# A change to a kernel

A Trainium2 kernel in raw Bass. Each change is traced through the code before it is run; then its result is given, and at the end why.

## The inputs

The reference program's inputs, by name, type and shape:

~~~text
L0_attn_x: float32 [2, 2048, 256]
L0_attn_rms_w: float32 [256]
L0_attn_Wf_w: float32 [256, 256]
L0_attn_Wf_b: float32 [256]
L0_attn_Wzg_w: float32 [256, 256]
L0_attn_Wz_w: float32 [256, 256]
L0_attn_Wga_w: float32 [256, 256]
L0_attn_Wgb_w: float32 [256, 256]
L0_attn_Wout_w: float32 [256, 256]
L0_attn_Wout_b: float32 [256]
L0_ffn_Wr: float32 [256, 4]
L0_ffn_br: float32 [4]
L0_ffn_Wg: float32 [4, 256, 1024]
L0_ffn_Wu: float32 [4, 256, 1024]
L0_ffn_Wd: float32 [4, 1024, 256]
L1_attn_W_in: float32 [1024, 256]
L1_attn_conv_w: float32 [512, 4]
L1_attn_conv_b: float32 [512]
L1_attn_W_x: float32 [160, 512]
L1_attn_W_dt: float32 [512, 128]
L1_attn_b_dt: float32 [512]
L1_attn_A_log: float32 [512, 16]
L1_attn_D: float32 [512]
L1_attn_W_out: float32 [256, 512]
L1_attn_b_out: float32 [256]
L1_ffn_weight: float32 [256, 256]
L1_ffn_bias: float32 [256]
~~~

## The kernel

This version passes the check below. Parts that the changes do not touch are left out, as marked.

~~~python
from contextlib import ExitStack
import concourse.bass as bass
from concourse import mybir
P = 128
B, T, D = 2, 2048, 256
KB = D // P
TILES = B * T // P
TPC = 4
CH = TPC * P
CPB = T // CH
CHUNKS = B * CPB
TPB = T // P
S0 = 256
SB = S0 // P
NE, FF = 4, 1024
FB = FF // P
HALF = FF // 2
SLOTS = TILES + NE - 1
ROWS = SLOTS + 1
FILL = 3
WIDE = D + 2
TOKENS = B * T
XG_BUFS = 8
BW_TILE = 3
POST_BUFS = 4
DI, DS, DR, KC = 512, 16, 128, 4
DB = DI // P
# ... lines 28 to 35 left out
U32 = mybir.dt.uint32
ALU = mybir.AluOpType
ACT = mybir.ActivationFunctionType
AX_X = mybir.AxisListType.X
# ... lines 40 to 42 left out
DBU_BUFS = 3
DA_BUFS = 8
X_STEPS = DB + 2
SOFT_STEPS = 2 * DB
AHEAD = 3
POOL_SPREADS = (4, 7, 10, 11)
# ... lines 49 to 80 left out
BANK_OF = {"X0": 0, "X1": 1, "X2": 0, "X3": 1, "G0": 0, "G1": 1, "DT": 0, "DL0": 0, "DL1": 0, "DL2": 0, "DL3": 0,
           "BT": 0, "DUT0": 0, "DUT1": 0, "DUT2": 0, "DUT3": 0, "XN0": 0, "XN1": 0, "YF0": 1, "YF1": 0, "YF2": 1,
           "YF3": 1, "BC": 1, "OUT0": 1, "OUT1": 1, "Z0": 1, "Z1": 1, "Z2": 1, "Z3": 1}
SUMS_AT = [[] for _ in range(UNITS)]
for n in (*range(DS - 3, DS), *range(DS - 3)):
    for d in range(DB):
        back = n >= DS - 3
        at = SUM_AT[n, d] if (n, d) in SUM_AT else DB * (n + 3) + d
        SUMS_AT[at].append((int(back), n, d))
CLAIMED = {"DT": PE_DT[0], "BC": PE_BC[0], "BT": PE_BT}
for h in range(2):
    CLAIMED[f"G{h}"], CLAIMED[f"OUT{h}"], CLAIMED[f"XN{h}"] = PE_G[2 * h], PE_OUT[TPC * h], PE_XN[h]
for d in range(DB):
    CLAIMED[f"X{d}"], CLAIMED[f"Z{d}"], CLAIMED[f"DL{d}"] = PE_X[KB * d], PE_Z[KB * d], PE_DL[d]
    CLAIMED[f"DUT{d}"], CLAIMED[f"YF{d}"] = PE_DUT[d], PE_YF[d]
JOBS = ("X0", "X1", "X2", "X3", "G0", "G1", "DT", "DL0", "DL1", "DL2", "DL3", "YF0", "YF1", "YF2", "YF3", "BC", "OUT0",
# ... lines 97 to 103 stand in the diff
        return tuple(FIRST_CLAIMS) if turn == -1 else ("XN0", "XN1")
    needs = {"G": turn < CHUNKS, "Y": 1 <= turn < CHUNKS, "O": 1 <= turn < CHUNKS, "XN": turn < CHUNKS - 2}
    return [name for name in CLAIMS if needs.get(name.rstrip("0123"), needs.get(name[0], turn < CHUNKS - 1))]
PLACE = {}
count = [0] * 8
# ... lines 109 to 113 left out
def build(nc, a, out):
    with ExitStack() as ctx:
        def sem(name):
            return ctx.enter_context(nc.semaphore(name))
# ... lines 118 to 120 left out
        c_rows = nc.dram_tensor("c_rows", (CHUNKS, DS, CH), F32).ap()
# ... lines 122 to 126 left out
        one = sb(ctx, "one", [P, 1])
# ... lines 128 to 134 left out
        cols1 = sb(ctx, "cols1", [P, DB, KC + 3])
        negA = sb(ctx, "negA", [P, DB, DS])
        dest_u = sb(ctx, "dest_u", [P, TILES], U32)
        top_w = sb(ctx, "top_w", [P, TILES])
        idx4 = sb(ctx, "idx4", [P, TPC], U32)
        neg_half = sb(ctx, "neg_half", [P, TILES])
        l0 = ExitStack()
        x_sb = sb(l0, "x_sb", [P, TILES, D])
# ... lines 143 to 152 left out
        mean0 = sb(l0, "mean0", [P, TILES])
        var0 = sb(l0, "var0", [P, TILES])
        tmp0 = sb(l0, "tmp0", [P, 4, TILES])
        rstd0 = sb(l0, "rstd0", [P, TILES])
        rr0 = sb(l0, "rr0", [P, TILES])
        rt = sb(l0, "rt", [P, 8, TILES, NE])
        rs = sb(l0, "rs", [P, 8, TILES])
        eidf = sb(l0, "eidf", [1, SLOTS + 1, NE])
        eid = sb(l0, "eid", [1, SLOTS + 1], I32)
        xn_st = sb(l0, "xn_st", [P, TPC, WIDE])
        id_u = sb(l0, "id_u", [P, TILES], U32)
# ... lines 164 to 202 left out
        xc = sb(l1, "xc", [P, DB, CH])
        delta = [sb(l1, f"delta{b}", [P, DB, CH]) for b in range(B)]
        duT = [sb(l1, f"duT{b}", [P, TPC, DI]) for b in range(B)]
        bT = [sb(l1, f"bT{b}", [P, TPC, DS]) for b in range(B)]
# ... lines 207 to 216 left out
        dbuT = [sb(l1, f"dbuT{i}", [P, TPC, DI]) for i in range(DBU_BUFS)]
        dA = sb(l1, "dA", [P, DA_BUFS, CH])
        diag_d = sb(l1, "diag_d", [P, DB, P])
        soft = du = xpad[:, :, KC - 1:]
        tap = y_fin = conv_y
        l1.close()
        bank = [ctx.enter_context(nc.psum_tensor(f"bank{i}", [P, 512], F32)) for i in range(8)]
# ... lines 224 to 251 left out
        st_ready = sem("st_ready")
# ... lines 253 to 260 left out
        mix_ready = sem("mix_ready")
        mix_added = sem("mix_added")
        mix_stored = sem("mix_stored")
        scattered = sem("scattered")
        eid_ready = sem("eid_ready")
# ... lines 266 to 292 left out
        xc_ready = sem("xc_ready")
        z_ready = sem("z_ready")
        skip_added = sem("skip_added")
        soft_step = sem("soft_step")
        soft_ready = sem("soft_ready")
        du_ready = sem("du_ready")
        a_pre = sem("a_pre")
        rstd1_ready = sem("rstd1_ready")
        c_stored = sem("c_stored")
# ... lines 302 to 307 stand in the diff
        carry_done = sem("carry_done")
        hc_ready = sem("hc_ready")
        y_added = sem("y_added")
        y_gated = sem("y_gated")
        out_ready = sem("out_ready")
# ... lines 313 to 321 left out
        def place(turn, name):
            return bank[PLACE[turn, name][0]]
        def wait_full(eng, turn, name):
            number, at = PLACE[turn, name]
            eng.wait_ge(full[number], at + 1)
        def wait_freed(eng, turn, name):
            number, at = PLACE[turn, name]
            eng.wait_ge(freed[number], at + 1)
# ... lines 330 to 336 left out
        def wait_past(eng, semaphore, value):
            if not isinstance(value, int) or value > 0:
                eng.wait_ge(semaphore, value)
        @block.sync
        def _(sp):
# ... lines 342 to 361 left out
            sp.dma_start(x_mix_t[:, :, 0:D], x_sb[:]).then_inc(x_copied, 16)
            def store_mixed(c):
                sp.wait_ge(mix_added, 2 * c + 2)
                sp.dma_start(x_mix_t[:, bass.ds(c * TPC, TPC), D:2 * D], mix_st).then_inc(mix_stored, 16)
            def load_up(j):
                e = sp.value_load(eid[0:1, bass.ds(j, 1)], min_val=0, max_val=NE - 1)
                sp.dma_start(w_gu[j % 2][:].rearrange("p n k f -> p (n k f)"),
                             a["w_gu"][:, bass.ds(e * (2 * KB * FF), 2 * KB * FF)]).then_inc(gu_loaded[j % 2], 16)
            sp.wait_ge(eid_ready, 1)
# ... lines 371 to 376 left out
            sp.wait_ge(scattered, 16 * TILES)
# ... lines 378 to 398 left out
            def load_xn(c):
                if c > 0:
                    wait_full(sp, c - 3, "XN1")
# ... lines 402 to 408 left out
            def store_c(c):
                wait_freed(sp, c - 1, "BC")
                sp.dma_start(c_rows[c:c + 1, :, :], bc_rows[DS:2 * DS, :]).then_inc(c_stored, 16)
            def load_c(q, m):
                sp.wait_ge(c_stored, 16 * q + 16)
                wait_past(sp, hc_ready, DS * q + 2 * m - 2)
# ... lines 415 to 439 left out
        def _(pool):
            pool.memset(empty[:, :, 0:D + 1], 0.0).then_inc(zero_set, 1)
            pool.memset(empty[:, :, D + 1:D + 2].bitcast(U32), TOKENS).then_inc(zero_set, 1)
            pool.memset(neg_half[:], -0.5).then_inc(set_done, 1)
            pool.memset(ones[:], 1.0).then_inc(set_done, 1)
            pool.memset(one[:], 1.0).then_inc(set_done, 1)
# ... lines 446 to 448 left out
            def then(ins):
                steps[0] += 1
                ins.then_inc(split_step, 1)
                pool.wait_ge(split_step, steps[0])
# ... lines 453 to 475 left out
            pool.tensor_tensor(rstd0[:], tmp0[:, 0, :], neg_half[:], ALU.pow).then_inc(rstd_ready, 1)
# ... lines 477 to 480 left out
            with pool.Fori(0, CHUNKS) as c:
                pool.wait_ge(st_ready, c + 1)
                pool.sem_inc(pool_passed, 1)
                for i in range(TPC):
                    pool.indirect_dma_start(
                        sorted_x[:], bass.IndirectOffsetOnAxis(idx4[:, i:i + 1], 0), xn_st[:, i, :], None,
                    ).then_inc(scattered, 16)
            pool.wait_ge(scattered, 16 * TILES)
            def row_id(j):
                return bass.IndirectOffsetOnAxis(xg[:, j % XG_BUFS, D + 1:D + 2].bitcast(U32), 0)
# ... lines 491 to 506 left out
            for j in range(SLOTS + 2):
                if j < SLOTS:
                    fetch(j)
                if 1 <= j <= SLOTS:
                    rstd(j - 1)
                if j >= 2:
                    scatter(j - 2)
# ... lines 514 to 520 stand in the diff
                o_st = g_out[q % B][:, 2 * h:2 * h + 2, :]
                wait_freed(pool, q + 1, f"OUT{h}")
                pool.wait_ge(x1_in, 16 * q + 16)
                pool.tensor_tensor(o_st, o_st, x1[:, 2 * h:2 * h + 2, :], ALU.add).then_inc(out_ready, 1)
# ... lines 525 to 534 stand in the diff
                    pool.wait_ge(scan_done, unit(CHUNKS - 1, DB * (DS - 1) + d + 1))
                    pool.wait_ge(c_loaded[1], 64 * CHUNKS)
                    pool.tensor_tensor(h[:, d, :], h[:, d, :], c_bc[:, STATE_BUFS - 1, :], ALU.mult).then_inc(part_pool, 1)
            for q in range(CHUNKS):
                for n in range(DS):
                    g = DS * q + n
                    h = hst[n % STATE_BUFS]
                    if g == CHUNKS * DS - 1:
# ... lines 543 to 550 left out
                    c = c_bc[:, n % STATE_BUFS, :].unsqueeze(1).broadcast_to([P, DB, CH])
                    pool.tensor_tensor(h[:], h[:], c, ALU.mult).then_inc(hc_ready, 1)
# ... lines 553 to 555 left out
                    if n + SPREAD_LEAD in POOL_SPREADS:
                        spread_du(q, n + SPREAD_LEAD)
                    if q >= 1 and n in POOL_RES:
                        residual(q - 1, POOL_RES.index(n))
            for i in range(TPC):
# ... lines 561 to 563 left out
                pool.tensor_tensor(o_st, o_st, x1[:, i, :], ALU.add).then_inc(tile_done, 1)
        @block.scalar
        def _(act):
# ... lines 567 to 571 left out
            def copy_logits(c, u):
                act.wait_ge(logits_made, c + 1)
                wait_past(act, logits_ready, c - 1)
                act.copy(logitsT[:, u, :], bank[4 + u][0:NE, :]).then_inc(logits_copied, 1)
            turn_inputs(0, 0)
            for c in range(1, CHUNKS):
                turn_inputs(c, c % 2)
                copy_logits(c - 1, (c - 1) % 2)
                if c == CHUNKS // 2:
                    act.wait_ge(ld_w0, 32)
                    act.wait_ge(ld_small, 16 * 4)
                    for k in range(KB):
                        act.activation(w0[:, :, k, :], w0[:, :, k, :], ACT.Copy,
                                       scale=cols0[:, k, 0:1]).then_inc(w0_scaled, 1)
            copy_logits(CHUNKS - 1, (CHUNKS - 1) % 2)
            def mixer(c):
                for s in range(SB):
# ... lines 589 to 591 left out
                    act.activation(f_sb[:, s, :], bank[2 + PROJ_F][:], ACT.Sigmoid,
                                   bias=cols0[:, s, 1:2]).then_inc(sig_ready, 1)
# ... lines 594 to 598 left out
            act.activation(rt[:, 2], rt[:, 1], ACT.Exp).then_inc(exp_ready, 1)
# ... lines 600 to 613 left out
            act.activation(negA[:], negA[:], ACT.Exp).then_inc(a_pre, 1)
            act.wait_ge(a_pre, 1)
            act.mul(negA[:], negA[:], -1.0).then_inc(a_pre, 1)
            def silu_out(j):
# ... lines 618 to 620 left out
                act.activation(ye[:, j % 2, :], bank[7][:, 0:D], ACT.Silu,
                               scale=xg[:, j % XG_BUFS, D:D + 1]).then_inc(ye_ready, 1)
# ... lines 623 to 640 left out
            def x_half(t, d):
                step = X_STEPS * (t + 1) + d
                b = (t + 1) % B
                wait_full(act, t, f"X{d}")
                if d == 0:
                    act.copy(xpad[:, :, 0:KC - 1], halo[b][:]).then_inc(x_padded, 1)
                act.copy(xpad[:, d, KC - 1:], place(t, f"X{d}")[:]).then_inc(x_padded, 1)
                act.wait_ge(x_padded, step + 2)
                act.activation(tap[:, d, :], xpad[:, d, 0:CH], ACT.Copy, scale=cols1[:, d, 0:1]).then_inc(tap_ready, 1)
                if d == DB - 1:
                    act.copy(halo[b][:], xpad[:, :, CH:CH + KC - 1]).then_inc(x_padded, 1)
            def silu_conv(t, d):
                wait_past(act, skip_added, t + 1)
                wait_freed(act, t, f"X{d}")
                act.activation(xc[:, d, :], conv_y[:, d, :], ACT.Silu, bias=cols1[:, d, KC:KC + 1]).then_inc(xc_ready, 1)
# ... lines 656 to 662 left out
            def turn_y(t, d):
                wait_full(act, t, f"YF{d}")
                if d == 0 and t + 1 < CHUNKS:
                    act.wait_ge(xc_ready, DB * (t + 1) + DB)
                is_freed(act.copy(y_fin[:, d, :], place(t, f"YF{d}")[:]), t, f"YF{d}")
            def softplus(t, d):
                M, step = place(t, f"DL{d}"), SOFT_STEPS * (t + 1) + 2 * d
                wait_full(act, t, f"DL{d}")
                act.activation(soft[:, d, :], M[:], ACT.Abs, bias=cols1[:, d, KC + 1:KC + 2]).then_inc(soft_step, 1)
                act.activation(M[:], M[:], ACT.Relu, bias=cols1[:, d, KC + 1:KC + 2])
                act.wait_ge(soft_step, step + 1)
                act.activation(soft[:, d, :], soft[:, d, :], ACT.Exp, scale=-1.0).then_inc(soft_step, 1)
                act.wait_ge(soft_step, step + 2)
                act.activation(soft[:, d, :], soft[:, d, :], ACT.Ln, bias=one[:]).then_inc(soft_ready, 1)
            def turn_du(t, d):
                wait_full(act, t, f"DUT{d}")
                is_freed(act.copy(duT[(t + 1) % B][:, :, d * P:(d + 1) * P],
                                  place(t, f"DUT{d}")[:].rearrange("p (t d) -> p t d", d=P)), t, f"DUT{d}")
            def slot(q, u):
                if q + 1 < CHUNKS:
                    if u in ACT_X:
                        x_half(q, ACT_X.index(u))
                    if u in ACT_SOFT:
                        softplus(q, ACT_SOFT.index(u))
                    if u in ACT_DUT:
                        turn_du(q, ACT_DUT.index(u))
# ... lines 689 to 696 left out
                if q >= 1 and u in ACT_YF:
                    turn_y(q, ACT_YF.index(u))
            def spread_du(q, p):
                n, i = divmod(p, TPC)
                if n in POOL_SPREADS:
# ... lines 702 to 714 stand in the diff
                act.activation(dA[:, at % DA_BUFS, :], delta[q % B][:, d, :], ACT.Exp,
                               scale=negA[:, d, n:n + 1]).then_inc(dA_ready, 1)
            act.wait_ge(scan_set, 3)
            for d in range(DB):
                x_half(-1, d)
# ... lines 720 to 736 stand in the diff
            for i in range(TPC):
                act.wait_ge(tile_turned, i + 1)
                act.copy(y_fin[:, :, i * P:(i + 1) * P],
                         bank[i][:].rearrange("p (d t) -> p d t", t=P)).then_inc(tile_copied, 1)
        @block.vector
        def _(v):
            steps = [0]
            def then(ins):
                steps[0] += 1
                ins.then_inc(v0, 1)
                v.wait_ge(v0, steps[0])
            def tile_sums(c):
                v.wait_ge(ld_x[c], 16)
                for t in range(c * TPC, (c + 1) * TPC):
                    v.bn_stats(st0[:, t:t + 1, :], x_sb[:, t:t + 1, :]).then_inc(tile_stats, 1)
            def statistics(i):
                lo = i * TILES // 2
                part = slice(lo, lo + TILES // 2)
                v.wait_ge(tile_stats, lo + TILES // 2)
                me, qe, mo, qo = (st0[:, part, k] for k in (1, 2, 4, 5))
                mean, var = mean0[:, part], var0[:, part]
                diff, sq = tmp0[:, 2, part], tmp0[:, 3, part]
                then(v.tensor_tensor(mean, me, mo, ALU.add))
                then(v.tensor_scalar(mean, mean, 0.5, None, ALU.mult))
                then(v.tensor_tensor(diff, me, mo, ALU.subtract))
                then(v.scalar_tensor_tensor(diff, diff, 0.25, diff, ALU.mult, ALU.mult))
                then(v.tensor_tensor(sq, qe, qo, ALU.add))
                then(v.scalar_tensor_tensor(var, sq, 1.0 / D, diff, ALU.mult, ALU.add))
                v.tensor_scalar(tmp0[:, 0, part], var, EPS, None, ALU.add)
                v.tensor_scalar(tmp0[:, 1, part], var, 1.0 + EPS, EPS * EPS, ALU.mult, ALU.add).then_inc(stats_ready, 1)
            def scaled_tiles(c, u):
                wait_past(v, xr_turned, KB * (c - 1))
                for i in range(TPC):
                    t = c * TPC + i
                    v.tensor_scalar(scaled_st[u][:, i, 0:D], x_sb[:, t:t + 1, :], mean0[:, t:t + 1],
                                    rr0[:, t:t + 1], ALU.subtract, ALU.mult).then_inc(xr_ready, 1)
# ... lines 773 to 788 left out
            then(v.tensor_tensor(rms, tmp0[:, 1, :], rr0[:], ALU.mult))
            v.wait_ge(rstd_ready, 1)
            then(v.tensor_tensor(rms, rms, rstd0[:], ALU.mult))
            def per_tile(x):
                return x.unsqueeze(2).broadcast_to([P, TILES, NE])
            def per_expert(x):
                return x.unsqueeze(1).broadcast_to([P, TILES, NE])
            br, prio = small[:, 0:NE], small[:, NE:2 * NE]
            steps128 = small[:, 2 * NE:2 * NE + TILES]
            slot_no = small[0:1, 2 * NE + TILES:2 * NE + TILES + SLOTS + 1]
            ids = small[:, 2 * NE + TILES + SLOTS + 1:]
            logits, shift, ex, eq, oh, tot, cum = (rt[:, k] for k in range(7))
            v.wait_ge(ld_small, 16 * 4)
            v.wait_ge(logits_ready, CHUNKS)
            then(v.tensor_tensor(logits, bank[7][:, 0:TILES * NE].rearrange("p (t e) -> p t e", e=NE),
                                 per_tile(rms), ALU.mult))
            then(v.tensor_tensor(logits, logits, per_expert(br), ALU.add))
            then(v.tensor_reduce(rs[:, 0, :], logits, AX_X, ALU.max))
            v.tensor_tensor(shift, logits, per_tile(rs[:, 0, :]), ALU.subtract).then_inc(shifted, 1)
            then(v.tensor_tensor(eq, logits, per_tile(rs[:, 0, :]), ALU.is_equal))
            then(v.tensor_tensor(eq, eq, per_expert(prio), ALU.mult))
            then(v.tensor_reduce(rs[:, 1, :], eq, AX_X, ALU.max))
            v.tensor_tensor(oh, eq, per_tile(rs[:, 1, :]), ALU.is_equal).then_inc(onehot_ready, 1)
            v.wait_ge(exp_ready, 1)
            then(v.tensor_reduce(rs[:, 2, :], ex, AX_X, ALU.add))
            then(v.reciprocal(top_w[:], rs[:, 2, :]))
            v.wait_ge(ranks_ready, 1)
            rank_ps = bank[7][:, TILES * NE:2 * TILES * NE].rearrange("p (t e) -> p t e", e=NE)
            then(v.tensor_copy(tot, bank[7][:, 2 * TILES * NE:3 * TILES * NE]))
# ... lines 818 to 861 stand in the diff
                    v.wait_ge(v_l0, w1)
                    v.wait_ge(carry_set, b + 1)
                    w2 = chain(v.tensor_tensor_scan(h_sb[:, s, :], f_sb[:, s, :], z_sb[:, s, :],
                                                    carry0[:, s:s + 1], ALU.mult, ALU.add))
# ... lines 866 to 868 left out
                    w4 = chain(v.tensor_tensor(sg_a[:, s, :], bank[2 + PROJ_GA][:], sg_a[:, s, :], ALU.mult))
                    v.wait_ge(v_l0, w4)
                    v.wait_ge(proj_ready, r + PROJ_GB + 1)
                    w5 = chain(v.tensor_tensor(og_sb[:, s, :], bank[2 + PROJ_GB][:], sg_a[:, s, :], ALU.mult))
                    v.wait_ge(v_l0, w5)
# ... lines 874 to 879 stand in the diff
                        wait_past(v, mix_stored, 16 * c)
                    v.tensor_tensor(mix_st[:, 2 * h:2 * h + 2, :],
                                    bank[7 - h][:].rearrange("p (t d) -> p t d", d=D),
                                    xn_st[:, 2 * h:2 * h + 2, 0:D], ALU.add).then_inc(mix_added, 1)
# ... lines 884 to 890 left out
            def hidden(j, half):
# ... lines 892 to 895 left out
                v.tensor_tensor(hidT[j % 2][:, part, :], silu_g[:, half, :].rearrange("p (f t) -> p f t", t=P),
                                bank[2 + 2 * half][:].rearrange("p (f t) -> p f t", t=P),
                                ALU.mult).then_inc(hid_ready, 1)
            def residual(j):
                u = j % POST_BUFS
                x1_e, made = row1[:, u, 0:D], 3 * j
# ... lines 902 to 905 left out
                v.tensor_tensor(x1_e, ye[:, j % 2, :], xm_in[:, u, D:2 * D], ALU.mult).then_inc(v_post, 1)
                v.wait_ge(v_post, made + 1)
                v.tensor_tensor(x1_e, x1_e, xm_in[:, u, 0:D], ALU.add).then_inc(x1_made, 1)
                v.wait_ge(x1_made, j + 1)
                v.bn_stats(st_e[:, u, :], x1_e).then_inc(v_post, 1)
                v.wait_ge(v_post, made + 2)
                v.bn_aggr(mv_e[:, u, 0:2], st_e[:, u, :]).then_inc(v_post, 1)
                v.wait_ge(v_post, made + 3)
                v.tensor_scalar(mv_e[:, u, 2:3], mv_e[:, u, 1:2], EPS, None, ALU.add).then_inc(var_ready, 1)
            def normed_row(j):
                u = j % POST_BUFS
                v.wait_ge(rstd1_ready, j + 1)
                v.tensor_scalar(row1[:, u, D:2 * D], row1[:, u, 0:D], mv_e[:, u, 0:1], mv_e[:, u, 3:4], ALU.subtract,
                                ALU.mult).then_inc(row_ready, 1)
            def binary_weights():
# ... lines 921 to 928 left out
                v.tensor_tensor(bw_t[:], bw_t[:], bw_w, ALU.add).then_inc(bw_ready, 1)
# ... lines 930 to 949 left out
            for d in range(DB):
                v.tensor_scalar(diag_d[:, d, :], ident[:], cols1[:, d, KC + 2:KC + 3], None,
                                ALU.mult).then_inc(scan_set, 1)
            def conv(t, d, part):
                M, step = place(t, f"X{d}"), 2 * DB * (t + 1) + 2 * d
                if part == 0:
                    v.wait_ge(tap_ready, DB * (t + 1) + d + 1)
                    v.scalar_tensor_tensor(M[:], M[:], cols1[:, d, KC - 1:KC], tap[:, d, :], ALU.mult,
                                           ALU.add).then_inc(conv_step, 1)
                if part == 1:
                    v.wait_ge(conv_step, step + 1)
                    v.scalar_tensor_tensor(M[:], xpad[:, d, 1:1 + CH], cols1[:, d, 1:2], M[:], ALU.mult,
                                           ALU.add).then_inc(conv_step, 1)
                if part == 2:
                    v.wait_ge(conv_step, step + 2)
                    is_freed(v.scalar_tensor_tensor(conv_y[:, d, :], xpad[:, d, 2:2 + CH], cols1[:, d, 2:3], M[:],
                                                    ALU.mult, ALU.add), t, f"X{d}")
            def gate_y(q, i):
                v.wait_ge(y_added, unit(q, UNITS))
                v.wait_ge(z_ready, q + 1)
                v.tensor_tensor(zy[q % B][:, i, :], bank[i][:], zy[q % B][:, i, :], ALU.mult).then_inc(y_gated, 1)
            def make_delta(t, d):
                v.wait_ge(soft_ready, DB * (t + 1) + d + 1)
                is_freed(v.tensor_tensor(delta[(t + 1) % B][:, d, :], place(t, f"DL{d}")[:], soft[:, d, :], ALU.add),
                         t, f"DL{d}")
            def turn_xn2(t, k):
                wait_full(v, t, f"XN{k}")
                is_freed(v.tensor_copy(xn2T[t % B][:, k, :], place(t, f"XN{k}")[:]), t, f"XN{k}")
            def z_part(t, i):
                wait_full(v, t, f"Z{i}")
                is_freed(v.tensor_copy(zy[(t + 1) % B][:, i, :], place(t, f"Z{i}")[:]), t, f"Z{i}")
            def dt_rows(t):
                wait_full(v, t, "DT")
                is_freed(v.tensor_copy(dt_sb[:], place(t, "DT")[:]), t, "DT")
            def bc(t):
                wait_full(v, t, "BC")
                wait_past(v, c_stored, 16 * (t + 1))
                is_freed(v.tensor_copy(bc_rows[:], place(t, "BC")[0:2 * DS, :]), t, "BC")
            def turn_b(t):
                wait_full(v, t, "BT")
                rows = place(t, "BT")[:, 0:TPC * 2 * DS].rearrange("p (t n) -> p t n", n=2 * DS)
                is_freed(v.tensor_copy(bT[(t + 1) % B][:], rows[:, :, 0:DS]), t, "BT")
            def result(t, h):
# ... lines 993 to 995 left out
                is_freed(v.tensor_tensor(g, place(t, f"OUT{h}")[:].rearrange("p (t d) -> p t d", d=D), g, ALU.mult),
                         t, f"OUT{h}")
            def slot(q, u):
                if q + 1 < CHUNKS:
                    if u in DVE_CONV:
                        conv(q, *divmod(DVE_CONV.index(u), KC - 1))
                    if u == DVE_DT:
                        dt_rows(q)
                    if u in DVE_DELTA:
                        make_delta(q, DVE_DELTA.index(u))
                    if u == DVE_BC:
                        bc(q)
                    if u == DVE_BT:
                        turn_b(q)
                    if u in DVE_Z:
                        z_part(q, DVE_Z.index(u))
# ... lines 1012 to 1016 left out
                if q + 2 < CHUNKS and u in DVE_XN:
                    turn_xn2(q, DVE_XN.index(u))
            v.wait_ge(scan_set, 7)
            for k in range(KB):
                turn_xn2(-2, k)
# ... lines 1022 to 1038 stand in the diff
                for u in range(UNITS):
                    n, d = divmod(u, DB)
                    h, at = hst[n % STATE_BUFS], unit(q, u)
                    v.wait_ge(dbu_full, at + 1)
                    v.wait_ge(dA_ready, at + 1)
                    wait_past(v, y_added, at - STATE_BUFS * DB + 1)
                    v.tensor_tensor_scan(h[:, d, :], dA[:, at % DA_BUFS, :], bank[4 + u % 2][:],
                                         carry1[q % B][:, n, d:d + 1], ALU.mult, ALU.add).then_inc(scan_done, 1)
                    slot(q, u)
            last = hst[(DS - 1) % STATE_BUFS]
            for d in range(DB // 2, DB):
                v.wait_ge(scan_done, unit(CHUNKS - 1, DB * (DS - 1) + d + 1))
                v.wait_ge(c_loaded[1], 64 * CHUNKS)
                v.tensor_tensor(last[:, d, :], last[:, d, :], c_bc[:, STATE_BUFS - 1, :], ALU.mult).then_inc(part_dve, 1)
            def tile_result(i):
# ... lines 1054 to 1056 left out
                v.tensor_tensor(g, bank[TPC + i][:, 0:D], g, ALU.mult).then_inc(tile_gated, 1)
            for i in range(TPC):
# ... lines 1059 to 1061 left out
                v.tensor_tensor(z, bank[i][:], z, ALU.mult).then_inc(y_gated, 1)
# ... lines 1063 to 1067 left out
        def _(pe):
# ... lines 1069 to 1100 left out
            def ranks():
# ... lines 1102 to 1104 left out
                oh = rt[:, 4].rearrange("p t e -> p (t e)")
                pe.matmul(bank[7][:, n:2 * n], tri[:], oh, start=True, stop=True)
                pe.matmul(bank[7][:, 2 * n:3 * n], ones[:], oh, start=True, stop=True).then_inc(ranks_ready, 1)
# ... lines 1108 to 1112 left out
            def project(c, s, w):
# ... lines 1114 to 1121 left out
                if s == 0 and w == PROJ_GB:
                    wait_past(pe, mix_added, 2 * c)
# ... lines 1124 to 1127 left out
            def mixer(c, ahead):
# ... lines 1129 to 1142 left out
                for h in range(2):
                    if h == 0:
                        wait_past(pe, mix_added, 2 * c - 1)
# ... lines 1146 to 1163 left out
            pe.wait_ge(eid_ready, 1)
# ... lines 1165 to 1177 left out
            def down(j, e):
                pe.wait_ge(hid_ready, 2 * j + 2)
                if j == 0:
                    pe.wait_ge(mix_added, 2 * CHUNKS)
# ... lines 1182 to 1218 left out
            def turn_xn2(t, k):
                pe.wait_ge(xn2_in, 16 * (t + 3))
                M = claim(t, f"XN{k}")
                for i in range(TPC):
                    ins = pe.transpose(M[:, i * P:(i + 1) * P], x_ld[:, i, k * P:(k + 1) * P], ident[:])
                is_full(ins, t, f"XN{k}")
            def x_half(t, d, k):
                if d == 0 and k == 0:
                    wait_freed(pe, t - 1, "XN1")
                M = claim(t, f"X{d}") if k == 0 else place(t, f"X{d}")
                ins = pe.matmul(M[:], w_in[:, k, d * P:(d + 1) * P], xn2T[(t + 1) % B][:, k, :], start=(k == 0),
# ... lines 1230 to 1232 left out
            def z_part(t, i, k):
                M = claim(t, f"Z{i}") if k == 0 else place(t, f"Z{i}")
                ins = pe.matmul(M[:], xn2T[(t + 1) % B][:, k, i * P:(i + 1) * P], w_in[:, k, DI:2 * DI], start=(k == 0),
                                stop=(k == KB - 1))
                if k == KB - 1:
                    is_full(ins, t, f"Z{i}")
            def gate_half(t, h, i):
                M = claim(t, f"G{h}") if i == 0 else place(t, f"G{h}")
                o, r = M[:, i * D:(i + 1) * D], (2 * h + i) * P
                if i == 0:
                    pe.matmul(M[:], ones_b[:], bias_b[:, B_GATE].rearrange("p h d -> p (h d)"), start=True, stop=False)
# ... lines 1244 to 1248 left out
            def turn_y(t, d):
                if d == 0:
                    pe.wait_ge(y_gated, TPC * t)
                M = claim(t, f"YF{d}")
                for i in range(TPC):
# ... lines 1254 to 1260 stand in the diff
                if d == DB - 1:
                    is_full(ins, t, name)
            def dt(t, d):
                if d == 0:
                    wait_freed(pe, t, "DT")
                M = claim(t, f"DL{d}")
                is_full(pe.matmul(M[:], w_dt[:, d * P:(d + 1) * P], dt_sb[:], start=True, stop=True), t, f"DL{d}")
            def turn_b(t):
                wait_freed(pe, t, "BC")
                M = claim(t, "BT")
                for i in range(TPC):
                    ins = pe.transpose(M[:, i * 2 * DS:(i + 1) * 2 * DS], bc_rows[:, i * P:(i + 1) * P],
# ... lines 1273 to 1279 stand in the diff
                is_full(ins, t, f"DUT{d}")
            def out_proj(t, h, part):
                i, half = divmod(part, 2)
                if h == 0 and part == 0:
                    wait_freed(pe, t, "YF3")
                M = claim(t, f"OUT{h}") if part == 0 else place(t, f"OUT{h}")
                o, r = M[:, i * D:(i + 1) * D], (2 * h + i) * P
                if part == 0:
                    pe.matmul(M[:], ones_b[:], bias_b[:, B_OUT].rearrange("p h d -> p (h d)"), start=True, stop=False)
# ... lines 1289 to 1293 left out
            def slot(q, u):
# ... lines 1295 to 1298 left out
                if q + 1 < CHUNKS and u in PE_DT:
                    low_rank(q, "DT", 0, DR, PE_DT.index(u))
# ... lines 1301 to 1304 left out
                if q + 1 < CHUNKS and u in PE_BC:
                    low_rank(q, "BC", DR, 2 * DS, PE_BC.index(u))
                if q >= 1 and u in PE_OUT:
                    out_proj(q, *divmod(PE_OUT.index(u), TPC))
                if q + 1 < CHUNKS and u == PE_BT:
                    turn_b(q)
                if q + 1 < CHUNKS and u in PE_DUT:
                    turn_du(q, PE_DUT.index(u))
                if q + 1 < CHUNKS and u in PE_Z:
                    z_part(q, *divmod(PE_Z.index(u), KB))
                if q + 2 < CHUNKS and u in PE_XN:
                    turn_xn2(q, PE_XN.index(u))
            def spread(q, u):
                n, d = divmod(u, DB)
                if d == 0 and n in POOL_SPREADS:
# ... lines 1320 to 1326 stand in the diff
                                       dbuT[(DS * q + n) % DBU_BUFS][:, i, d * P:(d + 1) * P], ident[:])
                ins.then_inc(dbu_full, 1)
            def add_skip(q, i):
                wait_past(pe, y_gated, TPC * (q - 1) + i + 1 if q else 0)
                for d in range(DB):
                    ins = pe.matmul(bank[i][:, d * P:(d + 1) * P], xc[:, d, i * P:(i + 1) * P], diag_d[:, d, :],
# ... lines 1333 to 1335 left out
            def add_up(q, n, d):
                pe.wait_ge(hc_ready, DS * q + n + 1)
                for i in range(TPC):
                    ins = pe.matmul(bank[i][:, d * P:(d + 1) * P], hst[n % STATE_BUFS][:, d, i * P:(i + 1) * P],
                                    ident[:], is_transpose=True, start=False, stop=(n == DS - 1 and d == DB - 1))
                ins.then_inc(y_added, 1)
            pe.wait_ge(scan_set, 7)
            for k in range(KB):
                turn_xn2(-2, k)
# ... lines 1345 to 1364 stand in the diff
                wait_freed(pe, -1, f"DUT{d}")
            spread(0, 0)
            for q in range(CHUNKS):
                for u in range(UNITS):
                    if u + 1 < UNITS:
                        spread(q, u + 1)
                    elif q + 1 < CHUNKS:
# ... lines 1372 to 1378 left out
            for n in range(DS - 3, DS - 1):
                for d in range(DB):
                    add_up(CHUNKS - 1, n, d)
            def add_last(d, i):
                last = hst[(DS - 1) % STATE_BUFS]
# ... lines 1384 to 1416 left out
def kernel(L0_attn_x, L0_attn_rms_w, L0_attn_Wf_w, L0_attn_Wf_b, L0_attn_Wzg_w, L0_attn_Wz_w, L0_attn_Wga_w,
# ... lines 1418 to 1423 left out
    def rows(w):
        w = np.asarray(w)
        return np.swapaxes(w.reshape(w.shape[0] // P, P, *w.shape[1:]), 0, 1)
# ... lines 1427 to 1432 left out
    ids = (np.arange(P)[:, None] * TILES + np.arange(TILES)).astype(np.float32)
# ... lines 1434 to 1466 left out
~~~

## The check

Each version is built for the chip and then run in the instruction-level simulator with its race detector on. The run must end, and the outputs must be finite and agree with the reference within bounds. A version can fail by a data race, a semaphore race, a deadlock, NaN or inf, wrong values, a read of memory that it has not written, or a refusal by the build. The simulator fills memory that was never written with NaN and refuses most reads of bytes that still belong to an earlier tile. The race detector takes semaphore waits and drains, with what follows from them, as order. Queue order serves between TensorE's matmuls and transposes, except in the row-tile case below; on another engine it does not order a compute instruction's write after an earlier compute instruction's read, whatever the distance. It also counts as data races, when nothing orders them, two engines on one PSUM bank and 32-partition quadrant, reads included; two matmuls from different row tiles of one tiling mode into one bank and quadrant; and two Pool instructions in which different Q7 cores both read or both write the same 16 partitions, the cores being counted from each operand's start partition. A wait on an engine's compute instruction covers its earlier compute instructions. Most reads of SBUF or PSUM bytes last written under another tensor's name are refused, padding included.

## Change 1, to the kernel above

~~~diff
--- before.py
+++ after.py
@@ -97,7 +97,8 @@
         "OUT1", "BT", "DUT0", "DUT1", "DUT2", "DUT3", "Z0", "Z1", "Z2", "Z3", "XN0", "XN1")
 CLAIMS = sorted(JOBS, key=lambda name: CLAIMED[name])
 FIRST_CLAIMS = {"X0": 0, "X1": 1, "X2": 2, "X3": 3, "Z0": 6, "Z1": 7, "Z2": 4, "Z3": 5, "DT": 0, "DL0": 1, "DL1": 2,
-                "DL2": 3, "DL3": 0, "BC": 6, "BT": 7, "DUT0": 1, "DUT1": 2, "DUT2": 3, "DUT3": 0, "XN0": 6, "XN1": 7}
+                "DL2": 3, "DL3": 0, "XN0": 6, "XN1": 7, "BC": 6, "BT": 7, "DUT0": 1, "DUT1": 2, "DUT2": 3, "DUT3": 0}
+FIRST_PIECES = 2
 FIRST_TURN, BANK_A, BANK_B = -2, 6, 7
 def claims_of(turn):
     if turn < 0:
@@ -302,6 +303,9 @@
         c_loaded = [sem(f"c_loaded{i}") for i in range(2)]
         dA_ready = sem("dA_ready")
         dbuT_act = sem("dbuT_act")
+        dbuT_first = sem("dbuT_first")
+        relu_ready = sem("relu_ready")
+        du_last = sem("du_last")
         dbuT_pool = sem("dbuT_pool")
         dbu_full = sem("dbu_full")
         scan_done = sem("scan_done")
@@ -514,7 +518,7 @@
             pool.sem_inc(layer0_done, 1)
             pool.wait_ge(layer0_done, 5)
             def make_du(t, d):
-                pool.wait_ge(xc_ready, DB * (t + 1) + DB)
+                pool.wait_ge(xc_ready, DB * (t + 1) + (DB if t >= 0 else d + 1))
                 wait_freed(pool, t, f"DL{d}")
                 pool.tensor_tensor(du[:, d, :], delta[(t + 1) % B][:, d, :], xc[:, d, :], ALU.mult).then_inc(du_ready, 1)
             def residual(q, h):
@@ -525,10 +529,12 @@
             def spread_du(q, n):
                 wait_past(pool, dbu_full, unit(q, DB * (n - DBU_BUFS) + DB))
                 wait_freed(pool, q - 1, "DUT3")
+                if q == 0:
+                    wait_freed(pool, -1, "BT")
                 at = DS * q + n
                 pool.tensor_tensor(dbuT[at % DBU_BUFS][:], duT[q % B][:],
                                    bT[q % B][:, :, n:n + 1].broadcast_to([P, TPC, DI]), ALU.mult).then_inc(dbuT_pool, 1)
-            for d in range(DB):
+            for d in range(DB - 1):
                 make_du(-1, d)
             def last_state(h):
                 for d in range(DB // 2):
@@ -702,13 +708,17 @@
                     return
                 if p == 0:
                     wait_freed(act, q - 1, "DUT3")
+                    if q == 0:
+                        wait_freed(act, -1, "BT")
                 if i == 0:
                     wait_past(act, dbu_full, unit(q, DB * (n - DBU_BUFS) + DB))
                 act.activation(dbuT[(DS * q + n) % DBU_BUFS][:, i, :], duT[q % B][:, i, :], ACT.Copy,
                                scale=bT[q % B][:, i, n:n + 1]).then_inc(dbuT_act, 1)
             def decay(q, u):
                 n, d = divmod(u, DB)
-                if u == 0:
+                if q == 0 and n == 0:
+                    wait_freed(act, -1, f"DL{d}")
+                elif u == 0:
                     wait_freed(act, q - 1, "DL3")
                 at = unit(q, u)
                 wait_past(act, scan_done, at - DA_BUFS + 1)
@@ -720,17 +730,43 @@
             for d in range(DB):
                 silu_conv(-1, d)
             act.preload_act_table_set("natural_log_exp_and_others")
-            for d in range(DB):
-                softplus(-1, d)
-            for d in range(DB):
-                turn_du(-1, d)
-            for p in range(AHEAD):
+            def first_abs(d):
+                wait_full(act, -1, f"DL{d}")
+                act.activation(soft[:, d, :], place(-1, f"DL{d}")[:], ACT.Abs,
+                               bias=cols1[:, d, KC + 1:KC + 2]).then_inc(soft_step, 1)
+            def first_exp(d, step):
+                act.wait_ge(soft_step, step)
+                act.activation(soft[:, d, :], soft[:, d, :], ACT.Exp, scale=-1.0).then_inc(soft_step, 1)
+            def first_ln(d, step):
+                act.wait_ge(soft_step, step)
+                act.activation(soft[:, d, :], soft[:, d, :], ACT.Ln, bias=one[:]).then_inc(soft_ready, 1)
+            first_abs(0)
+            first_abs(1)
+            first_exp(0, 1)
+            first_abs(2)
+            first_exp(1, 2)
+            first_ln(0, 3)
+            first_abs(3)
+            first_exp(2, 4)
+            first_ln(1, 5)
+            first_exp(3, 6)
+            first_ln(2, 7)
+            first_ln(3, 8)
+            turn_du(-1, 0)
+            decay(0, 0)
+            turn_du(-1, 1)
+            turn_du(-1, 2)
+            decay(0, 1)
+            turn_du(-1, 3)
+            for p in range(TPC - FIRST_PIECES):
                 spread_du(0, p)
             for q in range(CHUNKS):
                 for u in range(UNITS):
-                    decay(q, u)
+                    if q > 0 or u > 1:
+                        decay(q, u)
                     if u + AHEAD < UNITS:
-                        spread_du(q, u + AHEAD)
+                        if q > 0 or u + AHEAD >= TPC:
+                            spread_du(q, u + AHEAD)
                     elif q + 1 < CHUNKS:
                         spread_du(q + 1, u + AHEAD - UNITS)
                     slot(q, u)
@@ -818,44 +854,51 @@
             then(v.memset(rs[:, 3, :], 1.0))
             for e in range(NE):
                 then(v.tensor_tensor_scan(cum[:, :, e], rs[:, 3, :], tot[:, :, e], 0.0, ALU.mult, ALU.add))
-            cnt = cum[:, TILES - 1, :]
-            cmp = rt[:, 7].rearrange("p t e -> p (t e)").rearrange("p (e t) -> p e t", e=NE)
-            then(v.tensor_tensor(cmp, cnt.unsqueeze(2).broadcast_to([P, NE, TILES]),
-                                 steps128.unsqueeze(1).broadcast_to([P, NE, TILES]), ALU.is_gt))
-            nt, end, start = rs[:, 4, 0:NE], rs[:, 5, 0:NE], rs[:, 6, 0:NE]
-            then(v.tensor_reduce(nt, cmp, AX_X, ALU.add))
-            then(v.tensor_tensor_scan(end, rs[:, 3, 0:NE], nt, 0.0, ALU.mult, ALU.add))
-            then(v.tensor_tensor(start, end, nt, ALU.subtract))
-            then(v.tensor_tensor(cum, cum, tot, ALU.subtract))
-            then(v.tensor_tensor(cum, cum, rank_ps, ALU.add))
-            then(v.scalar_tensor_tensor(cum, per_expert(start), float(P), cum, ALU.mult, ALU.add))
-            then(v.tensor_tensor(cum, cum, oh, ALU.mult))
-            then(v.tensor_reduce(rs[:, 7, :], cum, AX_X, ALU.add))
-            then(v.tensor_copy(dest_u[:], rs[:, 7, :]))
-            then(v.tensor_copy(id_u[:], ids))
-            n_slot = SLOTS + 1
-            ef = eidf[:, :, 0:NE - 1]
-            then(v.tensor_tensor(ef, slot_no.unsqueeze(2).broadcast_to([1, n_slot, NE - 1]),
-                                 start[0:1, 1:NE].unsqueeze(1).broadcast_to([1, n_slot, NE - 1]), ALU.is_ge))
-            then(v.tensor_reduce(eidf[:, :, NE - 1], ef, AX_X, ALU.add))
-            v.tensor_copy(eid[:], eidf[:, :, NE - 1]).then_inc(eid_ready, 1)
+            def place_rows():
+                cnt = cum[:, TILES - 1, :]
+                cmp = rt[:, 7].rearrange("p t e -> p (t e)").rearrange("p (e t) -> p e t", e=NE)
+                then(v.tensor_tensor(cmp, cnt.unsqueeze(2).broadcast_to([P, NE, TILES]),
+                                     steps128.unsqueeze(1).broadcast_to([P, NE, TILES]), ALU.is_gt))
+                nt, end, start = rs[:, 4, 0:NE], rs[:, 5, 0:NE], rs[:, 6, 0:NE]
+                then(v.tensor_reduce(nt, cmp, AX_X, ALU.add))
+                then(v.tensor_tensor_scan(end, rs[:, 3, 0:NE], nt, 0.0, ALU.mult, ALU.add))
+                then(v.tensor_tensor(start, end, nt, ALU.subtract))
+                then(v.tensor_tensor(cum, cum, tot, ALU.subtract))
+                then(v.tensor_tensor(cum, cum, rank_ps, ALU.add))
+                then(v.scalar_tensor_tensor(cum, per_expert(start), float(P), cum, ALU.mult, ALU.add))
+                then(v.tensor_tensor(cum, cum, oh, ALU.mult))
+                then(v.tensor_reduce(rs[:, 7, :], cum, AX_X, ALU.add))
+                then(v.tensor_copy(dest_u[:], rs[:, 7, :]))
+                then(v.tensor_copy(id_u[:], ids))
+                n_slot = SLOTS + 1
+                ef = eidf[:, :, 0:NE - 1]
+                then(v.tensor_tensor(ef, slot_no.unsqueeze(2).broadcast_to([1, n_slot, NE - 1]),
+                                     start[0:1, 1:NE].unsqueeze(1).broadcast_to([1, n_slot, NE - 1]), ALU.is_ge))
+                then(v.tensor_reduce(eidf[:, :, NE - 1], ef, AX_X, ALU.add))
+                v.tensor_copy(eid[:], eidf[:, :, NE - 1]).then_inc(eid_ready, 1)
             def mixer(c, b):
                 k = [0]
                 def chain(ins):
                     k[0] += 1
                     ins.then_inc(v_l0, 1)
                     return c * L0_STEPS + k[0]
-                wait_past(v, scattered, 64 * c)
-                wait_past(v, mix_added, 2 * c)
-                for i in range(TPC):
-                    t = c * TPC + i
-                    v.tensor_scalar(xn_st[:, i, 0:D], x_sb[:, bass.ds(t, 1), :], mean0[:, bass.ds(t, 1)],
-                                    rstd0[:, bass.ds(t, 1)], ALU.subtract, ALU.mult)
-                v.tensor_copy(xn_st[:, :, D], top_w[:, bass.ds(c * TPC, TPC)])
-                v.tensor_copy(xn_st[:, :, D + 1].bitcast(U32), id_u[:, bass.ds(c * TPC, TPC)])
-                v.tensor_copy(idx4[:], dest_u[:, bass.ds(c * TPC, TPC)]).then_inc(st_ready, 1)
+                def rows():
+                    wait_past(v, scattered, 64 * c)
+                    wait_past(v, mix_added, 2 * c)
+                    for i in range(TPC):
+                        t = c * TPC + i
+                        v.tensor_scalar(xn_st[:, i, 0:D], x_sb[:, bass.ds(t, 1), :], mean0[:, bass.ds(t, 1)],
+                                        rstd0[:, bass.ds(t, 1)], ALU.subtract, ALU.mult)
+                    v.tensor_copy(xn_st[:, :, D], top_w[:, bass.ds(c * TPC, TPC)])
+                    v.tensor_copy(xn_st[:, :, D + 1].bitcast(U32), id_u[:, bass.ds(c * TPC, TPC)])
+                    v.tensor_copy(idx4[:], dest_u[:, bass.ds(c * TPC, TPC)]).then_inc(st_ready, 1)
+                first = isinstance(c, int) and c == 0
+                if not first:
+                    rows()
                 for s in range(SB):
                     r = 10 * c + 5 * s
+                    if first and s == 1:
+                        place_rows()
                     v.wait_ge(proj_ready, r + PROJ_Z + 1)
                     v.wait_ge(sig_ready, 6 * c + 3 * s + 2)
                     w1 = chain(v.tensor_tensor(z_sb[:, s, :], bank[2 + PROJ_Z][:], sg_z[:, s, :], ALU.mult))
@@ -874,6 +917,9 @@
                     v.tensor_tensor(gated[:, s, :], og_sb[:, s, :], h_sb[:, s, :],
                                     ALU.mult).then_inc(gated_ready, 1)
                 assert k[0] == SB * L0_SB == L0_STEPS
+                if first:
+                    rows()
+                    v.wait_ge(st_ready, 1)
                 for h in range(2):
                     v.wait_ge(mix_ready, 2 * c + h + 1)
                     if h == 0:
@@ -1022,17 +1068,39 @@
             for d in range(DB):
                 for part in range(KC - 1):
                     conv(-1, d, part)
-            for i in range(TPC):
-                z_part(-1, i)
+            def first_relu(d, step):
+                M = place(-1, f"DL{d}")
+                v.wait_ge(soft_step, step)
+                v.tensor_scalar(M[:], M[:], cols1[:, d, KC + 1:KC + 2], 0.0, ALU.add, ALU.max).then_inc(relu_ready, 1)
+            def first_delta(d):
+                v.wait_ge(relu_ready, d + 1)
+                make_delta(-1, d)
+            def first_piece(i):
+                v.tensor_scalar(dbuT[0][:, i, :], duT[0][:, i, :], bT[0][:, i, 0:1], None,
+                                ALU.mult).then_inc(dbuT_first, 1)
+            z_part(-1, 0)
+            z_part(-1, 1)
             dt_rows(-1)
-            make_delta(-1, 0)
-            bc(-1)
-            make_delta(-1, 1)
-            turn_b(-1)
-            for d in range(2, DB):
-                make_delta(-1, d)
             for k in range(KB):
                 turn_xn2(-1, k)
+            first_relu(0, 1)
+            first_relu(1, 2)
+            first_relu(2, 4)
+            first_delta(0)
+            first_relu(3, 6)
+            first_delta(1)
+            bc(-1)
+            first_delta(2)
+            first_delta(3)
+            wait_freed(v, -1, "DL3")
+            v.tensor_tensor(du[:, DB - 1, :], delta[0][:, DB - 1, :], xc[:, DB - 1, :], ALU.mult).then_inc(du_last, 1)
+            z_part(-1, 2)
+            turn_b(-1)
+            z_part(-1, 3)
+            wait_freed(v, -1, "DUT3")
+            wait_freed(v, -1, "BT")
+            for i in range(TPC - FIRST_PIECES, TPC):
+                first_piece(i)
             for q in range(CHUNKS):
                 if q > 1:
                     v.wait_ge(carry_done, DS * (q - 1))
@@ -1254,7 +1322,9 @@
                     ins = pe.transpose(M[:, i * P:(i + 1) * P], zy[(t - 1) % B][:, i, d * P:(d + 1) * P], ident[:])
                 is_full(ins, t, f"YF{d}")
             def low_rank(t, name, lo, n, d):
-                if d == 0:
+                if t < 0:
+                    pe.wait_ge(xc_ready, d + 1)
+                elif d == 0:
                     pe.wait_ge(xc_ready, DB * (t + 1) + DB)
                 M = claim(t, name) if d == 0 else place(t, name)
                 ins = pe.matmul(M[0:n, :], w_x[:, d, lo:lo + n], xc[:, d, :], start=(d == 0), stop=(d == DB - 1))
@@ -1273,7 +1343,10 @@
                                        ident[0:2 * DS, 0:2 * DS])
                 is_full(ins, t, "BT")
             def turn_du(t, d):
-                pe.wait_ge(du_ready, DB * (t + 1) + d + 1)
+                if t < 0 and d == DB - 1:
+                    pe.wait_ge(du_last, 1)
+                else:
+                    pe.wait_ge(du_ready, DB * (t + 1) + d + (0 if t >= 0 else 1))
                 M = claim(t, f"DUT{d}")
                 for i in range(TPC):
                     ins = pe.transpose(M[:, i * P:(i + 1) * P], du[:, d, i * P:(i + 1) * P], ident[:])
@@ -1320,7 +1393,9 @@
                     pe.wait_ge(dbuT_pool, len(POOL_SPREADS) * q + POOL_SPREADS.index(n) + 1)
                 elif d == 0:
                     made = sum(k not in POOL_SPREADS for k in range(n + 1))
-                    pe.wait_ge(dbuT_act, TPC * (DS - len(POOL_SPREADS)) * q + TPC * made)
+                    pe.wait_ge(dbuT_act, TPC * (DS - len(POOL_SPREADS)) * q + TPC * made - FIRST_PIECES)
+                    if q == 0 and n == 0:
+                        pe.wait_ge(dbuT_first, FIRST_PIECES)
                 wait_past(pe, scan_done, unit(q, u - 1))
                 for i in range(TPC):
                     ins = pe.transpose(bank[4 + u % 2][:, i * P:(i + 1) * P],
@@ -1345,20 +1420,28 @@
             for d in range(DB):
                 for k in range(KB):
                     x_half(-1, d, k)
-            for i in range(TPC):
+            for i in range(2):
                 for k in range(KB):
                     z_part(-1, i, k)
-            for d in range(DB):
+            for d in range(2):
                 low_rank(-1, "DT", 0, DR, d)
+            for k in range(KB):
+                turn_xn2(-1, k)
+            for d in range(2, DB):
+                low_rank(-1, "DT", 0, DR, d)
+            z_part(-1, 2, 0)
             for d in range(DB):
                 dt(-1, d)
             for d in range(DB):
                 low_rank(-1, "BC", DR, 2 * DS, d)
+            turn_du(-1, 0)
+            z_part(-1, 2, 1)
             turn_b(-1)
-            for d in range(DB):
+            turn_du(-1, 1)
+            for k in range(KB):
+                z_part(-1, 3, k)
+            for d in range(2, DB):
                 turn_du(-1, d)
-            for k in range(KB):
-                turn_xn2(-1, k)
             for i in range(2):
                 wait_freed(pe, -1, f"Z{2 + i}")
             for d in range(DB):
~~~

### Trace

1. Hunks in order.
- `FIRST_CLAIMS`: XN0/XN1 now precede BC/BT in banks 6 and 7; `FIRST_PIECES = 2`.
- New semaphores `dbuT_first`, `relu_ready`, `du_last`.
- Pool: `make_du` waits `d + 1` for t=-1 and runs only d=0..2; `spread_du` adds a wait on BT for q=0.
- ACT: `spread_du` and `decay` waits altered; the first softplus is unrolled without Relu; decay(0,0) and decay(0,1) come early; only pieces p=0,1 are spread.
- DVE layer 0: `place_rows` and `rows` move into `mixer(0)`.
- DVE first turn: Relu, `du[:, 3]` and two `dbuT[0]` pieces are added, and jobs reordered.
- PE: `low_rank`, `turn_du` and `spread` waits altered, first turn reordered.

2. Bank order against PE order. Bank 6 runs XN0(-2), Z0, XN0(-1), BC; bank 7 runs XN1(-2), Z1, XN1(-1), BT. PE issues Z0, Z1, then `turn_xn2(-1, k)`, then BC, then BT, which matches. Bank 0 is X0, DT, DL3, DUT3; bank 1 is X1, DL0, DUT0; bank 2 is X2, DL1, DUT1; bank 3 is X3, DL2, DUT2. These match too. Z2 and Z3 take banks 4 and 5. The DT and Z2 accumulation groups are interrupted only by matmuls into other banks; the Trainium skill says `first_mm` clears bits only in its own bank, so the partial sums stay.

3. Does `soft` overwrite `xpad` while the halo copy still reads it? `soft` aliases `xpad[:, :, KC-1:]`. PE now waits `xc_ready` 1, 2, 3, 4 for DT pieces. The fourth increment comes from `silu_conv(-1, 3)`, after the halo copy on ACT. DL0 follows DT, and `first_abs(0)` waits for DL0 full. The chain survives.

4. `soft_step` count: abs0=1, abs1=2, exp0=3, abs2=4, exp1=5, abs3=6, exp2=7, exp3=8. The exp waits 1, 2, 4, 6 and the ln waits 3, 5, 7, 8 each name their own producer. The DVE relu waits 1, 2, 4, 6 name abs0..3, so ACT has read each bank before DVE rewrites it. The total is 8 = `SOFT_STEPS`, so `softplus(0, d)` with step 8+2d is still aligned.

5. Relu on DVE: `tensor_scalar` with a `[P,1]` SBUF scalar plus immediate 0.0, ops add and max, one fp32 PSUM input and output: legal. `first_delta(d)` waits `relu_ready` d+1 before reading M, necessary because the Vector page of the Trainium skill says its drain does not make same-engine read-after-write safe. `make_delta` then waits `soft_ready` d+1, and ln runs in order 0..3. Values equal the old Abs/Relu/Exp/Ln sum.

6. `du`. Pool makes d=0..2 after `wait_freed(pool, -1, DLd)`, so `soft[d]` has been read. DVE makes d=3 after `wait_freed(v, -1, "DL3")`, which covers both its delta write and its soft read. `xc` is reached through `soft_ready` from ACT, after all silu_conv. PE waits `du_last` for d=3. `du_ready` now has 3 + 4t + d + 1 = 4(t+1)+d increments at (t,d), t>=0, exactly the new wait; at t=0, d=0 it is 4. Later overwriting of `xc` waits `skip_added`, and PE passed `du_last` before any skip. Consistent.

7. Deadlock walk of the first turn. PE: Z0, Z1, DT 0-1, XN (needs Z0/Z1 freed), DT 2-3, Z2 first half, DL0-3 (needs `dt_rows`), BC (needs XN0 freed), DUT0, Z2 second half, BT, DUT1, Z3, DUT2, DUT3. DVE: Z0, Z1, DT, XN, relus and deltas with `bc` between, du3, Z2, BT, Z3, then DUT3 and BT freed. DVE's relu3 needs abs3, behind only exp0, exp1 and ln0 on ACT. DVE's Z2 needs PE past DUT0, which needs delta0: done. Z3 needs DUT1, from Pool after delta1: done. ACT turns DUT0..3 as they fill, and decay(0,0), decay(0,1) need only DL0, DL1 freed. No cycle appears. `turn_xn2(-1)` needs `xn2_in` 32; `load_xn(1)` waits only for XN1(-2). It writes `xn2T[1]`, while Z2 and Z3 read `xn2T[0]`.

8. Early decays. `decay(0, u)` for u=0..3 waits DLu freed, hence its own delta slice. The loop starts at u=2 for q=0, so `dA_ready` still counts 1, 2, 3... in order. Slots 0 and 1 have no earlier scan.

9. Pieces. ACT makes p=0,1 of n=0; u=0 would give p=3, skipped by `u + AHEAD >= TPC`; u=1 gives p=4. DVE makes i=2,3. `dbuT_act` is therefore always two short, matched by `- FIRST_PIECES`: n=0 waits 2; q=1, n=0 waits 48+4-2=50, which is correct. PE also waits `dbuT_first` 2. Readers of `duT[0]` and `bT[0]` on ACT, DVE and Pool now wait both DUT3 and BT freed. The next write to `dbuT[0]`, at n=3, waits `dbu_full` 4, which follows PE's reads and its wait on DVE's pieces.

10. Layer 0: does `place_rows` reach its inputs? It reads `rank_ps` in bank 7, `tot`, `cum`, `start`, all written with `then` earlier. It now stands after mixer(0)'s s=0, before s=1. Projections use banks 2..6. The mixed output uses bank 7 for h=0, and its wait for c=0 on `mix_added` is nil. The remaining guard is `gated_ready`; both gated halves are needed for the sum, and the second increment follows `place_rows` on DVE. PE's exact wait is in omitted lines, so a per-half wait is not excluded, and nothing printed shows one.

11. Does `first` ever hold? The calls of DVE's `mixer` are omitted. `wait_past` distinguishes ints from loop values, consistent with a peeled chunk 0. `eid_ready` now arrives after project(0,0); the printed PE wait on it stands after the `mixer` definition and before `down`. Whether the mixer calls precede it is unprinted. SP's wait on it feeds weight loads and nothing printed that mixer(0) needs.

12. `rows()` in mixer(0) runs before the mixed add. `v.wait_ge(st_ready, 1)` rides the last instruction of `rows` and covers the `xn_st` writes, replacing the old cover from `chain` waits. `dest_u`, `id_u` and `top_w` were waited through `then`. Pool's `st_ready` c+1 count stays one per chunk.

13. Forecast: no printed line breaks. The riskiest new access is the late `rank_ps` read in bank 7, closed if PE's mix waits for both gated halves; within the first turn, the Relu in PSUM is closed by `v.wait_ge(soft_step, step)`. A pass is expected, with a bank-7 data race as the residue.

Verdict before the run: it passes the check (chance of passing: 77 in 100).

### Result

The version passed the check. It also gave the right result on a Trainium2 chip.

## Why change 1 passed

A near version failed with a data race:

~~~text
RaceCondition: Single-core race (core 0)
READ(xn_st) without proper synchronization with prior op WRITE(xn_st) which is DVE instruction #126, but this READ is only synchronized with DVE instructions through #125.
Prior Instruction I-5074 : DVE TensorScalarPtr out=[dt.float32@xn_st_set:[[1032, 128], [1, 256]]] in=[dt.float32@x_sb_set:[[8192, 128], [1, 256]], dt.float32@mean0_set:[[32, 128], [1, 1]], dt.float32@rstd0_set:[[32, 128], [1, 1]]] op0=AluOpType.subtract reverse0=False op1=AluOpType.mult reverse1=False apply_transpose=False is_tensor_scalar_addr=False is_scalar_tensor_tensor=False is_tensor_tensor_scan=False negate_second_output=False 
[cut]
~~~

From that version to this one:

~~~diff
--- before.py
+++ after.py
@@ -920,4 +920,5 @@
                 if first:
                     rows()
+                    v.wait_ge(st_ready, 1)
                 for h in range(2):
                     v.wait_ge(mix_ready, 2 * c + h + 1)
~~~

The likeliest place to break is `mixer(0)` on the Vector engine. `rows()` now fills `xn_st` after both passes of the `s` loop, directly before the mixed add that takes `xn_st[:, 2 * h:2 * h + 2, 0:D]` as input. In the old order `rows()` came first, and the later `v.wait_ge(v_l0, w1)` waits covered its writes. Other chunks still call `rows()` first.

The line that keeps the new order right is `v.wait_ge(st_ready, 1)`. `st_ready` rides the `idx4` copy, the last instruction of `rows()`, and a wait on an engine's compute instruction covers its earlier compute instructions.

The near version differs by that line alone. Its message names a DVE write of `xn_st` from `x_sb`, `mean0` and `rstd0`, a `rows()` instruction, as #126, while the read is synchronized only through #125. The reader is not named in the printed part; it is likely the mixed add. #125 is likely the last `gated` multiply: `mix_ready`, whose increment is in left-out lines, presumably comes from the TensorEngine, which can vouch only for the Vector work it waited on.

The deciding rule is the check's: same-engine queue order does not make this read safe. The Trainium skill agrees that the Vector drain gives no read-after-write safety, but found one intervening operation enough. The near version's effect on a chip: not run.

The trace in hindsight. Step 12 decided it: it names `v.wait_ge(st_ready, 1)` as the cover for the `xn_st` writes, replacing the `chain` waits, which is what the near run shows.

Step 7 is false in "behind only exp0, exp1 and ln0": abs0, abs1 and abs2 also precede abs3 on that queue. They need DL0 to DL2 full, which the `dt` calls supply, so no cycle follows.

Step 10 is false in "all written with `then` earlier": `rank_ps` is written by TensorEngine matmuls into bank 7, which the Vector engine covers with `v.wait_ge(ranks_ready, 1)`, and `start` is written inside `place_rows` itself. No fault follows, since that wait stands before `place_rows` and `start` is written with `then`.

Step 10 also rested on left-out lines for PE's `gated_ready` wait, and step 11 for the mixer calls and whether they precede PE's `eid_ready` wait. The pass settles both doubts for the check: no bank 7 race and no deadlock. Step 13 ranked the `rank_ps` read and the Relu as riskiest; the near version broke at step 12's place.

To carry over. When a block of writes is moved later on one engine, to just before that engine's own read of the bytes, list the waits that used to fall between them and check that a wait on the block's last instruction now stands there.
